# A change to a kernel

A Trainium2 kernel in raw Bass. Each change is traced through the code before it is run; then its result is given, and at the end why.

## The inputs

From the reference program:

~~~python
kernel_name = 'mk_seq_preln_d1_jaxref_r4_629980'
_drawn_inputs = setup_inputs
def setup_inputs(seed: int=0):
    np.random.seed(seed)
    _w = jnp.asarray
    def _L0_attn_setup():
        import jax, jax.numpy as jnp
        import numpy as np
        HID = 512
        HEADS = 16
        HD = HID // HEADS
        EPS = 1e-06
        def _heads(x, b, s):
            return x.reshape(b, s, HEADS, HD).transpose(0, 2, 1, 3)
        key = jax.random.key(seed)
        ks = jax.random.split(key, 9)
        s = 1.0 / np.sqrt(HID)
        return {'hidden_states': jax.random.normal(ks[0], (4, 1024, HID), jnp.float32), 'q_w': jax.random.normal(ks[1], (HID, HID), jnp.float32) * s, 'q_b': jnp.zeros((HID,), jnp.float32), 'k_w': jax.random.normal(ks[2], (HID, HID), jnp.float32) * s, 'k_b': jnp.zeros((HID,), jnp.float32), 'v_w': jax.random.normal(ks[3], (HID, HID), jnp.float32) * s, 'v_b': jnp.zeros((HID,), jnp.float32), 'o_w': jax.random.normal(ks[4], (HID, HID), jnp.float32) * s, 'o_b': jnp.zeros((HID,), jnp.float32)}
    _L0_attn_in = _L0_attn_setup()
    def _L0_ffn_setup():
        import math
        import jax, jax.numpy as jnp
        import numpy as np
        NUM_EXPERTS = 8
        TOP_K = 2
        CAP_FACTOR = 1.25
        D_MODEL = 512
        D_HIDDEN = 2048
        B, S = (4, 512)
        key = jax.random.key(seed)
        ks = jax.random.split(key, 6)
        x = jax.random.normal(ks[0], (B, S, D_MODEL), dtype=jnp.float32)
        gating_w = jax.random.normal(ks[1], (D_MODEL, NUM_EXPERTS), dtype=jnp.float32) * (1.0 / math.sqrt(D_MODEL))
        w1 = jax.random.normal(ks[2], (NUM_EXPERTS, D_MODEL, D_HIDDEN), dtype=jnp.float32) * (1.0 / math.sqrt(D_MODEL))
        b1 = jnp.zeros((NUM_EXPERTS, D_HIDDEN), dtype=jnp.float32)
        w2 = jax.random.normal(ks[3], (NUM_EXPERTS, D_HIDDEN, D_MODEL), dtype=jnp.float32) * (1.0 / math.sqrt(D_HIDDEN))
        b2 = jnp.zeros((NUM_EXPERTS, D_MODEL), dtype=jnp.float32)
        return {'x': x, 'gating_w': gating_w, 'w1': w1, 'b1': b1, 'w2': w2, 'b2': b2}
    _L0_ffn_in = _L0_ffn_setup()
    _d = {'L0_attn_hidden_states': _L0_attn_in['hidden_states'], 'L0_attn_q_w': _L0_attn_in['q_w'], 'L0_attn_q_b': _L0_attn_in['q_b'], 'L0_attn_k_w': _L0_attn_in['k_w'], 'L0_attn_k_b': _L0_attn_in['k_b'], 'L0_attn_v_w': _L0_attn_in['v_w'], 'L0_attn_v_b': _L0_attn_in['v_b'], 'L0_attn_o_w': _L0_attn_in['o_w'], 'L0_attn_o_b': _L0_attn_in['o_b'], 'L0_ffn_gating_w': _L0_ffn_in['gating_w'], 'L0_ffn_w1': _L0_ffn_in['w1'], 'L0_ffn_b1': _L0_ffn_in['b1'], 'L0_ffn_w2': _L0_ffn_in['w2'], 'L0_ffn_b2': _L0_ffn_in['b2']}
    _x0 = _d['L0_attn_hidden_states']
    _d['L0_attn_hidden_states'] = jax.random.normal(jax.random.fold_in(jax.random.key(seed), 1), (4, 1024, 512), dtype=_x0.dtype)
    del _x0
    return _d
def setup_inputs(seed=0):
    import zlib
    import numpy as np
    out = dict(_drawn_inputs(seed))
    spreads = {'L0_attn_q_b': (0.0, 0.685),
     'L0_attn_k_b': (0.0, 0.8),
     'L0_attn_v_b': (0.0, 0.1),
     'L0_attn_o_b': (0.0, 0.1),
     'L0_ffn_b1': (0.0, 0.1),
     'L0_ffn_b2': (0.0, 0.1)}
    factors = {'L0_attn_q_w': 3.376}
    for name, (base, spread) in spreads.items():
        noise = np.random.default_rng([zlib.crc32(name.encode()), seed]).standard_normal(out[name].shape)
        drawn = base * np.exp(spread * noise) if base else spread * noise
        out[name] = jnp.asarray(drawn.astype(out[name].dtype))
    for name, factor in factors.items():
        out[name] = (out[name] * factor).astype(out[name].dtype)
    return out
~~~

## The kernel

This version passes the check below. Parts that the changes do not touch are left out, as marked.

~~~python
from contextlib import ExitStack
import concourse.bass as bass
from concourse import mybir
F32 = mybir.dt.float32
F32R = mybir.dt.float32r
I32 = mybir.dt.int32
ALU = mybir.AluOpType
ACT = mybir.ActivationFunctionType
AX = mybir.AxisListType
P = 128
HEAD_DIM = 32
LN_EPS = 1e-5
# ... lines 13 to 18 left out
def moe_block(nc, x_in, wq_t, bq, wk_t, bk, wv_t, bv, wo_t, bo, gate_w, w1, b1, w2, b2, out):
    B, S, D = x_in.shape
    E, _, HID = w1.shape
    T = B * S
    NT = S // P
    NTILES = B * NT
    KC = D // P
    G = KC
    HPG = P // HEAD_DIM
    CAP = T * TOP_K * CAPACITY_NUM // (E * CAPACITY_DEN)
    STRIDE = CAP + P
    SLOTS = E * STRIDE
    BT = 4
    TT = BT * P
    MC = HID // P
    PAIRS = MC // 2
    HB = S // 512
    R = NT * E
# ... lines 37 to 48 stand in the diff
        def sb(name, shape, dt=F32, scope=ctx):
            return scope.enter_context(nc.sbuf_tensor(name, shape, dt))
        def sem(name):
            return ctx.enter_context(nc.semaphore(name))
        low = [ctx.enter_context(nc.psum_tensor(f"bank{i}", [P, 512], F32)) for i in range(2)]
        pair_v = ctx.enter_context(nc.psum_tensor("pair_v", [P, 1024], F32))
        pair_o = ctx.enter_context(nc.psum_tensor("pair_o", [P, 1024], F32))
        high = [ctx.enter_context(nc.psum_tensor(f"bank{i}", [P, 512], F32)) for i in (6, 7)]
        bank = low + [pair_v[:, 0:512], pair_v[:, 512:1024], pair_o[:, 0:512], pair_o[:, 512:1024]] + high
        ident = sb("ident", [P, P])
# ... lines 59 to 70 left out
        tab_s = sb("tab_s", [P, BT, 2])
        pa = ExitStack()
        sa = lambda name, shape, dt=F32: sb(name, shape, dt, pa)
        whi, wlo = {}, {}
        DE = D + E
        whi["k"], wlo["k"] = sa("wk_hi", [P, KC, D], F32R), sa("wk_lo", [P, KC, D], F32R)
        whi["v"], wlo["v"] = sa("wv_hi", [P, KC, DE], F32R), sa("wv_lo", [P, KC, DE], F32R)
        xt_hi = sa("xt_hi", [P, KC, S], F32R)
# ... lines 79 to 84 stand in the diff
        vx = sa("vx", [P, 2, G, P + 1])
        qe = sa("qe", [P, 512])
        bkb = sa("bkb", [P, D])
        bvb = sa("bvb", [P, D])
        kvb = sa("kvb", [P, G, P])
        qp = sa("qp", [P, QSLOTS, KC, 512])
        whi["o"], wlo["o"] = sa("wo_hi", [P, KC, DE], F32R), sa("wo_lo", [P, KC, DE], F32R)
        xb = sa("xb", [P, XRING, D])
# ... lines 93 to 106 left out
        gw = sa("gw", [P, KC, 2 * E])
        bot = sa("bot", [P, KC])
# ... lines 109 to 149 left out
        n_ = sem
        x_landed = [n_(f"x_landed{i}") for i in range(XRING)]
        r_landed = [n_(f"r_landed{i}") for i in range(RRING)]
        st_landed = [n_(f"st_landed{i}") for i in range(4)]
        small_landed = n_("small_landed")
        const_done, const_set, mask_cut = n_("const_done"), n_("const_set"), n_("mask_cut")
        ones_set = n_("ones_set")
        dconst_done, tab_zeroed, base_zeroed = n_("dconst_done"), n_("tab_zeroed"), n_("base_zeroed")
        zrow_stored = n_("zrow_stored")
        tab_stored = n_("tab_stored")
# ... lines 160 to 165 stand in the diff
        v_full, v_read, v_done = n_("v_full"), n_("v_read"), n_("v_done")
        kv_acc = n_("kv_acc")
        ks_done, kvb_done, kvd_done = n_("ks_done"), n_("kvb_done"), n_("kvd_done")
        q_full, qm_done, qe_done, qp_done = n_("q_full"), n_("qm_done"), n_("qe_done"), n_("qp_done")
        bq_ready = n_("bq_ready")
        num_full, z_read, z_rec, at_done = n_("num_full"), n_("z_read"), n_("z_rec"), n_("at_done")
        o_full, x1_done = n_("o_full"), n_("x1_done")
        x1_stored = [n_(f"x1_stored{i}") for i in range(2)]
# ... lines 174 to 177 left out
        gw_landed, gw_hi, gw_lo = n_("gw_landed"), n_("gw_hi"), n_("gw_lo")
        gwb_done = n_("gwb_done")
        wot_full, wot_read = n_("wot_full"), n_("wot_read")
# ... lines 181 to 186 left out
        cum_read, rec_done = n_("cum_read"), n_("rec_done")
# ... lines 188 to 190 left out
        early_done = n_("early_done")
        xg_cleared = n_("xg_cleared")
        pb = ExitStack()
        W = P + HPG
        V0, O0 = 244, 260
        KV0 = (254, 0)
        Z0 = 272
        CUM0 = 256
# ... lines 199 to 204 stand in the diff
        KVD = NT + KV
        ROUTE = NT + OUT
        STEPS = NTILES + OUT
        TAIL = NTILES + KV + 1
        FRESH = TAIL - OUT
        Z_MOVES = NTILES - NT
        GATES = 9
        LOGITS, GATE_VALUES, CHOICES, COUNTS, POSITIONS, RECORDS = ((0, 0, 1), (1, 1, 2), (1, 1, 3), (2, 2, 4), (2, 2, 5),
# ... lines 213 to 216 left out
        EARLY_TABLE = (EARLY_BATCHES - 1) * NT + ROUTE + LANDED
# ... lines 218 to 223 left out
        def tile_at(t, lag):
            v = t - lag
            return v if 0 <= v < NTILES else None
# ... lines 227 to 229 left out
        def routed_at(t, steps):
            for b in range(B - 1):
                if t == NT * b + ROUTE + steps[b]:
                    return b
            return None
        def cum_bank(b):
            return bank[0][:, 0:2 * R] if b < B - 1 else bank[3][:, CUM0:CUM0 + 2 * R]
        def z_cols(v):
            return bank[5][:, Z0:Z0 + W] if v < Z_MOVES else bank[3][:, 0:W]
# ... lines 239 to 244 stand in the diff
        planned, plan_ready = n_("planned"), n_("plan_ready")
        def carry(eng):
            eng.sem_inc(carrier, 1)
        def tiles_of(eng, e):
            n = eng.value_load(plan[0:1, slice(e, e + 1) if isinstance(e, int) else bass.ds(e, 1)],
                               min_val=0, max_val=64 * (TPE * E + 1) + 63)
            return (n >> 4) & 3, (n >> 2) & 3, n & 3, n >> 6
        def matrix_half(m, half):
            return stage[:, m % 2, 1024 * half:1024 * (half + 1)].rearrange("p (c d) -> p c d", c=KC // 2)
# ... lines 254 to 295 left out
        h_bank = bank[1:3]
        et_bank = bank[3:5]
        y_bank = [bank[i] for i in (0, 5, 6, 7)]
# ... lines 299 to 305 left out
        block = ctx.enter_context(nc.Block())
        @block.sync
        def _(sp):
            def load_x(v):
                if v >= XRING:
                    sp.wait_ge(xn_done, v - XRING + 1)
                sp.dma_start(xb[:, v % XRING, :], xrows[v // NT, v % NT]).then_inc(x_landed[v % XRING], 16)
            def load_residual(v):
# ... lines 314 to 321 stand in the diff
                    sp.wait_ge(st_lo, 2 * (m - 1))
                for half in range(2):
                    load_half(m, w, half)
            def store_rows(v):
                sp.wait_ge(x1_done, v + 1)
                sp.dma_start(out_t[v // NT, v % NT], x1[:, v % 2, :]).then_inc(x1_stored[v % 2], 16)
            def store_normed(v):
                sp.wait_ge(x1n_done, v + 1)
                sp.dma_start(normed_t[v // NT, v % NT], x1n[:, v % 2, :]).then_inc(x1n_stored[v % 2], 16)
            def store_pads():
                sp.wait_ge(dconst_done, 3)
                zeros = zrow[:].unsqueeze(1).to_broadcast([P, PAD // P, D])
                sp.dma_start(normed[T:T + PAD, :].rearrange("(r p) d -> p r d", p=P), zeros).then_inc(zrow_stored, 16)
                sp.dma_start(out[T:T + PAD, :].rearrange("(r p) d -> p r d", p=P), zeros).then_inc(zrow_stored, 16)
                sp.dma_start(table[0:SLOTS, :].rearrange("(p s) c -> p s c", p=P), tabinit[:]).then_inc(tab_stored, 16)
# ... lines 337 to 343 stand in the diff
            load_matrix(1, wk_t)
            load_x(2)
            sp.dma_start(bkb[:], bk.partition_broadcast(P)).then_inc(small_landed, 16)
# ... lines 347 to 353 stand in the diff
            def load_w1(e, j):
                w1v = w1[e] if isinstance(e, int) else w1[bass.ds(e, 1)].rearrange("a d h -> (a d) h")
                sp.dma_start(w1_raw[:, :, 256 * j:256 * (j + 1)],
                             w1v[:, 256 * j:256 * (j + 1)].rearrange("(c p) h -> p c h", p=P)) \
                    .then_inc(w1_landed[j], 16)
            def load_w2(e, j):
                w2v = w2[e] if isinstance(e, int) else w2[bass.ds(e, 1)].rearrange("a h d -> (a h) d")
                sp.dma_start(w2_raw[:, 2 * j:2 * j + 2, :],
                             w2v[256 * j:256 * (j + 1), :].rearrange("(c p) d -> p c d", p=P)) \
                    .then_inc(w2_landed[j], 16)
            def load_b2(e):
# ... lines 365 to 370 stand in the diff
                    load_matrix(3, wo_t)
                    with nc.allow_non_contiguous_dma(reason="biases laid out by partition"):
                        sp.dma_start(b1_all[:], b1.rearrange("e (c p) -> p e c", p=P)).then_inc(b1_landed, 16)
                if t == 6:
                    store_pads()
                if tile_at(t, RESIDUAL - 1) is not None:
                    load_residual(t - RESIDUAL + 1)
                if tile_at(t, OUT) is not None:
                    store_rows(t - OUT)
# ... lines 380 to 385 stand in the diff
                    load_w1(0, EARLY_LOADS[t])
                if t == EARLY_W2:
                    sp.wait_ge(num_full, NTILES - NT)
                    load_w2(0, 0)
                    load_b2(0)
            sp.wait_ge(num_full, NTILES)
            load_w2(0, 1)
            store_normed(NTILES - 2)
# ... lines 394 to 403 left out
            sp.wait_ge(plan_ready, 1)
            with sp.Fori(0, E - 1) as e:
                _, _, extra, before = tiles_of(sp, e)
                g = before + extra
                for s in range(1, MC + LAG, 2):
                    if s < MC:
                        sp.wait_ge(h_full, MC * g + s + 1)
                        carry(sp)
                        load_w1(e + 1, s // 2)
                    if s > LAG:
                        sp.wait_ge(mm2_done, MC * g + s - LAG + 1 + 4)
                        carry(sp)
                        load_w2(e + 1, s // 2 - 1)
                sp.wait_ge(y_set, BT * (g + 1))
                carry(sp)
                load_b2(e + 1)
        @block.gpsimd
        def _(pool):
            nc.gpsimd.memset(ident[:], 0.0).then_inc(const_set, 1)
# ... lines 423 to 434 left out
            nc.gpsimd.affine_select(out=ident[:], in_=ident[:], compare_op=ALU.not_equal, fill=1.0, base=0,
# ... lines 436 to 450 left out
            def load_table(e, t):
                at_ = (slice(e, e + 1) if isinstance(e, int) else bass.ds(e, 1),
                       slice(t, t + 1) if isinstance(t, int) else bass.ds(t, 1))
# ... lines 454 to 498 left out
            def norm_scale_2(v, part):
                one = slice(v, v + 1)
# ... lines 501 to 510 left out
            for t in range(STEPS):
                v = tile_at(t, RESIDUAL)
                if v is not None:
                    if v == 0:
                        pool.wait_ge(small_landed, 80)
# ... lines 516 to 524 left out
                for part in range(4):
                    b = batch_at(t, ROUTE + SCATTERS[part])
# ... lines 527 to 530 left out
                v = tile_at(t, STATS)
                if v is not None:
                    one = slice(v, v + 1)
                    norm_scale(v, mv_done, mv[:, v, 1:2], ve[:, one], rstd[:, one], ve_done, rstd_done)
                    nc.gpsimd.tensor_tensor(std[:, one], ve[:, one], rstd[:, one], ALU.mult).then_inc(std_done, 1)
                b = batch_at(t, ROUTE + LANDED)
# ... lines 537 to 582 left out
        def _(act):
            def matrix_hi(m, half):
                act.wait_ge(st_landed[2 * (m % 2) + half], 16 * (m // 2 + 1))
                nc.scalar.activation(whi[MATRICES[m]][:, 2 * half:2 * half + 2, 0:D], matrix_half(m, half), ACT.Copy) \
                    .then_inc(st_hi, 1)
            act.sem_inc(h32_done, 2)
            def split_hi(src, dst, done):
                nc.scalar.activation(dst, src[:].rearrange("p (c t) -> p c t", c=KC), ACT.Copy).then_inc(done, 1)
# ... lines 591 to 598 left out
            def rows_hi(g, k):
                act.wait_ge(et_full, KC * g + k + 2)
                src = h_bank[k % 2] if isinstance(g, int) and g == 0 else et_bank[k % 2]
                nc.scalar.activation(et_hi[:, k, :], src[:], ACT.Copy).then_inc(et_split_hi, 1)
# ... lines 603 to 607 left out
            def b1_load(e, before):
                src = b1_all[:, e, :] if isinstance(e, int) else b1_all[:, bass.ds(e, 1), :].rearrange("p a c -> p (a c)")
                act.wait_ge(h32_done, MC * before + 2)
                carry(act)
                nc.scalar.activation(b1_cur[:], src, ACT.Copy).then_inc(b1_copied, 1)
# ... lines 613 to 630 left out
            def tile_end(e, g, split, last):
# ... lines 632 to 642 left out
                    w1_split(e + 1, 6)
                relu(g + 1, 1)
                if split:
                    w2_split(e + 1, 5)
                    w1_split(e + 1, 7)
                relu(g + 1, 2)
                if split:
                    w2_split(e + 1, 6)
# ... lines 651 to 656 stand in the diff
            def normalize_x1(v):
                act.wait_ge(shift2_done, v + 1)
                if v >= 2:
                    act.wait_ge(x1n_stored[v % 2], 16 * (v // 2))
                nc.scalar.activation(x1n[:, v % 2, :], x1[:, v % 2, :], ACT.Identity, scale=rstd2[:, v:v + 1],
                                     bias=shift2[:, v:v + 1]).then_inc(x1n_done, 1)
            def variance_x1(v):
                act.wait_ge(mean2_done, v - FRESH + 1)
                nc.scalar.activation(xb[:, 0, :], x1[:, v % 2, :], ACT.Square, scale=-1.0, bias=mv2[:, v, 0:1],
                                     accum_out=mv2[:, v, 1:2]).then_inc(mv2_done, 1)
            for t in range(STEPS):
# ... lines 668 to 671 left out
                v = tile_at(t, VK)
                if v is not None:
                    act.wait_ge(v_full, v + 1)
                    if v >= 2:
                        act.wait_ge(kv_acc, v - 1)
                    nc.scalar.activation(vx[:, v % 2, :, 0:P],
                                         pair_v[:, V0:V0 + D].rearrange("p (g c) -> p g c", g=G), ACT.Copy)
                    nc.scalar.activation(lgx[:, v, :], pair_v[:, V0 + D:V0 + DE], ACT.Copy).then_inc(v_read, 1)
                    act.wait_ge(v_read, v + 1)
                    nc.scalar.activation(pair_v[:, 512:V0 + DE], zrow[:, 0:V0 + DE - 512], ACT.Copy).then_inc(v_done, 1)
                if t == MATRIX_STEPS[0]:
# ... lines 683 to 692 stand in the diff
                    nc.scalar.activation(whi["v"][:, :, D:DE], gw[:, :, 0:E], ACT.Copy).then_inc(gw_hi, 1)
                for m_ in range(1, KC):
                    if t == MATRIX_STEPS[m_]:
                        matrix_hi(m_, 0)
                        matrix_hi(m_, 1)
                if t == GATES:
                    for c in range(KC - 1):
                        gate_turned(c)
                if t == GATES + 1:
                    gate_turned(KC - 1)
                if t == GATES + 2:
                    act.wait_ge(wog_full, 1)
                    nc.scalar.activation(whi["o"][:, :, D:DE],
                                         bank[6][:, 0:KC * E].rearrange("p (c e) -> p c e", e=E), ACT.Copy).then_inc(wog_hi, 1)
                v = tile_at(t, TURN_A)
                if v is not None:
# ... lines 709 to 711 left out
                    split_hi(bank[7], at_hi[:, v % 2], att_hi_done)
# ... lines 713 to 717 left out
                if t == EARLY_TABLE + 1:
                    act.wait_ge(q_full, N_ATT)
                    act.wait_ge(kvd_done, 2 * B)
                    nc.scalar.activation(xg[:], zrow[:].unsqueeze(1).to_broadcast([P, BT, D]), ACT.Copy).then_inc(xg_cleared, 1)
                v = tile_at(t, VK)
                if v is not None:
                    act.wait_ge(kt_done, v + 1)
                    if v >= 1:
                        act.wait_ge(kp_done, v)
# ... lines 727 to 732 stand in the diff
                    if r == 0:
                        act.wait_ge(bq_ready, 2)
                    else:
                        act.wait_ge(qp_done, r)
                    nc.scalar.activation(qe[:], bank[1][:], ACT.Relu, scale=-1.0, bias=bq_neg[:, r % KC:r % KC + 1]) \
                        .then_inc(qm_done, 1)
                    act.wait_ge(qm_done, r + 1)
                    nc.scalar.activation(qe[:], qe[:], ACT.Exp, scale=-1.0).then_inc(qe_done, 1)
                for k in EARLY_TURN.get(t, ()):
                    rows_hi(0, k)
                if t in EARLY_W1:
                    act.wait_ge(q_full, N_ATT)
# ... lines 745 to 784 left out
        def _(dve):
# ... lines 786 to 810 left out
            def matrix_lo(m, half):
                two = slice(2 * half, 2 * half + 2)
                dve.wait_ge(st_hi, 2 * m + half + 1)
                ve_.tensor_tensor(wlo[MATRICES[m]][:, two, 0:D], matrix_half(m, half),
                                  whi[MATRICES[m]][:, two, 0:D].bitcast(F32), ALU.subtract).then_inc(st_lo, 1)
            def split_lo(src, dst, hi, done):
                ve_.tensor_tensor(dst, src[:].rearrange("p (c t) -> p c t", c=KC), hi.bitcast(F32),
                                  ALU.subtract).then_inc(done, 1)
            def w1_lo_part(e, j):
                dve.wait_ge(w1_split_hi, PAIRS * e + j + 1)
                cols = slice(256 * j, 256 * (j + 1))
                ve_.tensor_tensor(w1_lo[:, :, cols], w1_raw[:, :, cols], w1_hi[:, :, cols].bitcast(F32),
                                  ALU.subtract).then_inc(w1_ready, 1)
            def w2_lo_part(e, j):
                dve.wait_ge(w2_split_hi, PAIRS * e + j + 1)
                two = slice(2 * j, 2 * j + 2)
                ve_.tensor_tensor(w2_lo[:, two, :], w2_raw[:, two, :], w2_hi[:, two, :].bitcast(F32),
                                  ALU.subtract).then_inc(w2_ready, 1)
            def rows_lo(g, k):
                dve.wait_ge(et_split_hi, KC * g + k + 1)
                src = h_bank[k % 2] if isinstance(g, int) and g == 0 else et_bank[k % 2]
                ve_.tensor_tensor(et_lo[:, k, :], src[:], et_hi[:, k, :].bitcast(F32), ALU.subtract) \
# ... lines 833 to 859 left out
            def tile_end(e, g, split, last):
# ... lines 861 to 869 left out
                    w1_lo_part(e + 1, 6)
                hidden(g + 1, 1)
                if split:
                    w2_lo_part(e + 1, 5)
                    w1_lo_part(e + 1, 7)
                hidden(g + 1, 2)
                if split:
                    w2_lo_part(e + 1, 6)
# ... lines 878 to 886 stand in the diff
            def statistics(v):
                dve.wait_ge(x_landed[v % XRING], 16 * (v // XRING + 1))
                if v >= 2:
                    dve.wait_ge(xn_done, v - 1)
                ve_.bn_stats(stats[:, v % 2, :], xb[:, v % XRING, :]).then_inc(stats_done, 1)
                dve.wait_ge(stats_done, v + 1)
                ve_.bn_aggr(mv[:, v, :], stats[:, v % 2, :]).then_inc(mv_done, 1)
            def state(b):
                dve.wait_ge(kv_acc, NT * (b + 1))
                acc = [bank[3 + r][:, KV0[r]:KV0[r] + 2 * (P + 1)].rearrange("p (g c) -> p g c", g=2) for r in range(2)]
# ... lines 897 to 935 left out
            def keys(v):
# ... lines 937 to 939 left out
                ve_.tensor_tensor(kt[:], bank[1][:], bkb[:], ALU.add).then_inc(kt_done, 1)
# ... lines 941 to 946 left out
            def queries_mapped(r):
                dve.wait_ge(qe_done, r + 1)
                half = r // KC
                if half >= QSLOTS:
                    dve.wait_ge(num_full, 4 * (half - QSLOTS + 1))
                ve_.scalar_tensor_tensor(out=qp[:, q_slot(half), r % KC, :], in0=bank[1][:],
                                         scalar=bq_one[:, r % KC:r % KC + 1], in1=qe[:], op0=ALU.add,
                                         op1=ALU.max).then_inc(qp_done, 1)
            def attention(v):
                dve.wait_ge(num_full, v + 1)
                sides = ((bank[6][:, 0:(G - 1) * W], slice(0, G - 1)), (z_cols(v), slice(G - 1, G)))
                for src, gs in sides:
                    ve_.tensor_scalar(zi[:, 0, gs, :], src.rearrange("p (g c) -> p g c", c=W)[:, :, P:W], Z_EPS,
# ... lines 960 to 967 left out
                for src, gs in sides:
                    ng = gs.stop - gs.start
                    ins = ve_.tensor_tensor(
                        at[:, v % 2, P * gs.start:P * gs.stop].rearrange("p (g h c) -> p g h c", h=HPG, c=HEAD_DIM),
                        src.rearrange("p (g c) -> p g c", c=W)[:, :, 0:P].rearrange("p g (h c) -> p g h c", h=HPG),
                        zi[:, 1, gs, :].unsqueeze(3).to_broadcast([P, ng, HPG, HEAD_DIM]), ALU.mult)
                ins.then_inc(at_done, 1)
            PARTS = (6, 6, 8, 6, 6)
            def stepper(b, part):
                k = [sum(PARTS) * b + sum(PARTS[:part]), 0]
                def step(ins):
                    k[1] += 1
                    ins.then_inc(route, 1)
# ... lines 981 to 987 left out
            def route_logits(b):
                step, k = stepper(b, 0)
                tiles = slice(NT * b, NT * (b + 1))
# ... lines 991 to 1025 left out
            def route_positions(b):
# ... lines 1027 to 1033 left out
                ve_.tensor_tensor(pos[:].rearrange("p t e -> p e t"),
                                  cum_bank(b)[:, 0:R].rearrange("p (t e) -> p e t", e=E), base[:, :, 0:NT],
                                  ALU.add).then_inc(cum_read, 1)
                dve.wait_ge(cum_read, b + 1)
# ... lines 1038 to 1044 left out
            def route_records(b):
# ... lines 1046 to 1048 left out
                both = lambda c: m[:, c:c + 2, :]
                step(ve_.tensor_tensor(tmp[:], pos[:].unsqueeze(1).to_broadcast([P, 2, NT, E]), oh[:], ALU.mult))
                step(ve_.tensor_reduce(both(SA), tmp[:], AX.X, ALU.add))
                step(ve_.tensor_scalar(both(VA), both(SA), float(CAP), float(SLOTS), ALU.is_ge, ALU.mult))
                step(ve_.tensor_tensor(both(SA), both(SA), both(VA), ALU.add))
                step(ve_.scalar_tensor_tensor(out=slot_i[:, b % 2], in0=both(I1), scalar=float(STRIDE), in1=both(SA),
                                              op0=ALU.mult, op1=ALU.add))
                step(ve_.tensor_tensor(rec[:, b % 2, :, :, 1], both(G1),
                                       col(WS).unsqueeze(1).to_broadcast([P, 2, NT]), ALU.mult))
# ... lines 1058 to 1069 stand in the diff
                    ve_.tensor_tensor(wlo["v"][:, :, D:DE], gw[:, :, 0:E], whi["v"][:, :, D:DE].bitcast(F32),
                                      ALU.subtract).then_inc(gw_lo, 1)
                if t == GATES:
                    dve.wait_ge(small_landed, 80)
                    ve_.tensor_tensor(gw[:, :, E:2 * E], gw[:, :, 0:E], bot[:].unsqueeze(2).to_broadcast([P, KC, E]),
                                      ALU.mult).then_inc(gwb_done, 1)
                if t == GATES + 2:
                    dve.wait_ge(wog_hi, 1)
                    ve_.tensor_tensor(wlo["o"][:, :, D:DE], bank[6][:, 0:KC * E].rearrange("p (c e) -> p c e", e=E),
                                      whi["o"][:, :, D:DE].bitcast(F32), ALU.subtract).then_inc(wog_lo, 1)
                    ve_.tensor_copy(gate_sums[:], bank[6][:, KC * E:KC * E + 2 * E]).then_inc(sums_read, 1)
                    dve.wait_ge(sums_read, 1)
                if t == QUERY - 1:
                    dve.wait_ge(small_landed, 80)
                    ve_.tensor_scalar(bq_neg[:], bqt[:], -1.0, None, ALU.mult).then_inc(bq_ready, 1)
                    ve_.tensor_scalar(bq_one[:], bqt[:], 1.0, None, ALU.add).then_inc(bq_ready, 1)
                v = tile_at(t, NUM)
                if v is not None and t >= TAIL:
                    attention(v)
                v = tile_at(t, OUT)
                if v is not None and t < TAIL:
                    residual(v)
                v = tile_at(t, VK)
                if v is not None:
# ... lines 1094 to 1099 stand in the diff
                    split_lo(bank[7], at_lo[:, v % 2], at_hi[:, v % 2], att_lo_done)
                v = tile_at(t, OUT)
                if v is not None:
                    if t >= TAIL:
                        residual(v)
                    else:
                        statistics_x1(v)
# ... lines 1107 to 1112 stand in the diff
                b = batch_at(t, KVD - 1)
                if b is not None:
                    state(b)
                v = tile_at(t, NORM)
                if v is not None:
                    normalize_x(v)
                if t == MATRIX_STEPS[0] - 1:
                    matrix_lo(0, 0)
                v = tile_at(t, STATS)
# ... lines 1122 to 1136 left out
                r = tile_at(t, QUERY)
# ... lines 1138 to 1163 left out
            def planning(ins):
                k[0] += 1
                ins.then_inc(planned, 1)
# ... lines 1167 to 1218 left out
        def _(pe):
# ... lines 1220 to 1222 left out
            def warm(times, cols=P):
                for _ in range(times):
                    mm_(bank[6][0:cols, 0:cols], ones[:, 0:cols], ones[:, 0:cols], start=True, stop=True)
# ... lines 1226 to 1229 left out
            def product(out_, left, right, n, first=True, last=True, matrix=None, shared=False, begun=None):
                for c in range(n):
                    if matrix is not None and c % 2 == 0:
                        pe.wait_ge(st_lo, 2 * matrix + c // 2 + 1)
                    lh, ll = left(c)
                    rh, rl = right(c)
                    ins = mm_(out_, lh, rh, start=(first and c == 0), stop=False, skip_group_check=shared)
                    if begun is not None and c == 0:
                        ins.then_inc(begun, 1)
# ... lines 1239 to 1247 stand in the diff
                    for h in range(BT):
                        pe.wait_ge(gathered[h], 16 * (g + 1))
                pe.wait_ge(et_ready, KC * g + k0 + 1)
                for k in (k0, k0 + 1):
                    for h in range(BT):
                        ins = nc.tensor.transpose(et_bank[k % 2][:, P * h:P * (h + 1)], xg[:, h, P * k:P * (k + 1)],
                                                  ident[:])
                    ins.then_inc(et_full, 1)
            def rows_turned_early(k):
# ... lines 1257 to 1263 left out
                for h in range(BT):
                    ins = nc.tensor.transpose(h_bank[k % 2][:, P * h:P * (h + 1)], xg[:, h, P * k:P * (k + 1)], ident[:])
                ins.then_inc(et_full, 1)
            def first_layer(e, g, s, blocks):
# ... lines 1268 to 1272 left out
                cols = slice(P * s, P * (s + 1))
                product(h_bank[s % 2][:, 0:P * blocks], lambda k: (w1_hi[:, k, cols], w1_lo[:, k, cols]),
                        lambda k: (et_hi[:, k, 0:P * blocks], et_lo[:, k, 0:P * blocks]), KC).then_inc(h_full, 1)
            def second_layer(e, g, n, blocks):
# ... lines 1277 to 1282 left out
                for h in Y_ORDER[BT - blocks:]:
                    toks = slice(P * h, P * (h + 1))
                    idle = y_full if n == MC - 1 and signals == 0 and blocks < BT else None
                    ins = product(y_bank[h][:], lambda k: (h_hi[:, n % 4, toks], h_lo[:, n % 4, toks]),
# ... lines 1287 to 1289 left out
                    if n == MC - 1 and signals <= 2:
                        ins.then_inc(y_full, 1)
                ins.then_inc(mm2_done, 1)
            def tile(e, g, blocks):
                for s in range(MC + LAG):
                    if s < MC:
                        first_layer(e, g, s, blocks)
                    if s == TURN:
                        rows_turned(g + 1, 0)
                    if s >= LAG:
                        second_layer(e, g, s - LAG, blocks)
                    if s == MC:
                        rows_turned(g + 1, 2)
            def counts(b):
                pe.wait_ge(cnt_done, b + 1)
                c2 = cnt[:].rearrange("p t e -> p (t e)")
                mm_(cum_bank(b)[:, 0:R], upper[:], c2, start=True, stop=True)
                mm_(cum_bank(b)[:, R:2 * R], ones[:], c2, start=True, stop=True).then_inc(cum_full, 1)
            def gate_turn(c):
                if c == 0:
# ... lines 1310 to 1316 stand in the diff
                for c in range(KC):
                    for k in range(KC):
                        mm_(bank[6][:, E * c:E * (c + 1)], wot[:, c, P * k:P * (k + 1)], gw[:, k, 0:E], start=(k == 0),
                            stop=(k == KC - 1))
                for k in range(KC):
                    ins = mm_(bank[6][:, KC * E:KC * E + 2 * E], ones[:], gw[:, k, :], start=(k == 0), stop=(k == KC - 1))
                ins.then_inc(wog_full, 1)
            def attention_rows(t):
                v = tile_at(t, TURN_A)
                if v is not None:
# ... lines 1327 to 1329 left out
                    turn(bank[7], at[:, v % 2, :]).then_inc(att_full, 1)
            def sums(t):
                v = tile_at(t, NUM)
                if v is not None:
                    b = v // NT
                    half = v // 4
                    pe.wait_ge(kvd_done, 2 * (b + 1))
                    pe.wait_ge(qp_done, KC * (half + 1))
# ... lines 1338 to 1343 left out
                    for g in range(G):
                        q_ = qp[:, q_slot(half), g, P * (v % 4):P * (v % 4 + 1)]
                        dst = bank[6][:, W * g:W * (g + 1)] if g < G - 1 else z_cols(v)
                        ins = mm_(dst, q_, kvd[:, b % 2, g, :], start=True, stop=True)
                    ins.then_inc(num_full, 1)
            warm(2)
            warm(7, 1)
            for t in range(STEPS):
                v = tile_at(t, VK)
# ... lines 1353 to 1355 left out
                if v is not None:
                    toks = slice(P * (v % NT), P * (v % NT + 1))
                    rows_ = lambda k: (xt_hi[:, k, toks], xt_lo[:, k, toks])
                    pe.wait_ge(xt_lo_done, v + 1)
# ... lines 1360 to 1364 left out
                if v is not None:
                    b = batch_at(t, KVD)
                    if b is not None:
                        pe.wait_ge(kvb_done, G * (b + 1))
                    if v == 0:
                        pe.wait_ge(gw_lo, 1)
                        pe.wait_ge(half_zeroed, 2)
                    product(pair_v[:, 512:V0 + DE], rows_,
# ... lines 1373 to 1385 stand in the diff
                if t == GATES + 1:
                    gate_turn(KC - 1)
                if t == GATES + 2:
                    gate_products()
                if t >= TAIL:
                    sums(t)
                    attention_rows(t)
                v = tile_at(t, OUT)
# ... lines 1394 to 1409 left out
                v = tile_at(t, VK)
                if v is not None:
                    r = tile_at(t - 1, QUERY)
                    if r is not None:
                        pe.wait_ge(qp_done, r + 1)
                    elif v >= 1:
                        pe.wait_ge(kt_done, v)
                    product(bank[1][:], rows_, lambda k: (whi["k"][:, k, :], wlo["k"][:, k, :]), KC,
                            matrix=1 if v == 0 else None).then_inc(k_full, 1)
                b = routed_at(t, COUNTS)
                if b is not None:
                    pe.wait_ge(xt_lo_done, min(NTILES, t - TURN_X + 1))
                    counts(b)
                if t < TAIL:
                    attention_rows(t)
                    sums(t)
                if t == NTILES + OUT - 1:
                    first_layer(0, 0, 1, BT)
                v = tile_at(t, KV)
                if v is not None:
                    i = v % NT
                    pe.wait_ge(kp_done, v + 1)
                    pe.wait_ge(v_done, min(NTILES, t - VK + 1))
# ... lines 1433 to 1437 left out
                    for g in range(G):
                        first = KV0[g // 2] + (P + 1) * (g % 2)
                        dst = bank[3 + g // 2][:, first:first + P + 1]
                        ins = mm_(dst, kp[:, v % 2, P * g:P * (g + 1)], vx[:, v % 2, g, :],
                                  start=(i == 0 and g % 2 == 0), stop=(i == NT - 1), skip_group_check=True)
                    ins.then_inc(kv_acc, 1)
                r = tile_at(t, QUERY)
                if r is not None:
                    o, h = r % KC, (r // KC) % HB
                    pe.wait_ge(st_lo, 6)
                    pe.wait_ge(xt_lo_done, 4 * (r // KC) + 4)
# ... lines 1449 to 1451 left out
                    product(bank[1][:], lambda k: (whi["q"][:, k, P * o:P * (o + 1)], wlo["q"][:, k, P * o:P * (o + 1)]),
                            lambda k: (xt_hi[:, k, 512 * h:512 * (h + 1)], xt_lo[:, k, 512 * h:512 * (h + 1)]),
                            KC).then_inc(q_full, 1)
# ... lines 1455 to 1458 left out
            for s in range(2, MC + LAG):
                if s < MC:
                    first_layer(0, 0, s, BT)
                if s == EARLY_NEXT:
                    pe.wait_ge(cum_read, B)
# ... lines 1464 to 1480 left out
def kernel(**inputs):
# ... lines 1482 to 1487 left out
    for name in [f"L0_attn_{n}" for n in _INS] + [f"L0_ffn_{n}" for n in _FFN]:
# ... lines 1489 to 1493 left out
        args.append(nc.dram_tensor(f"{name}_dram", a.shape, _mybir.dt.from_np(a.dtype), kind="ExternalInput").ap())
    x = inputs["L0_attn_hidden_states"]
    b, s, d = x.shape
    out = nc.dram_tensor("out_dram", (b * s + PAD, d), _mybir.dt.float32, kind="ExternalOutput").ap()
# ... lines 1498 to 1500 left out
~~~

## The check

Each version is built for the chip and then run in the instruction-level simulator with its race detector on. The run must end, and the outputs must be finite and agree with the reference within bounds. A version can fail by a data race, a semaphore race, a deadlock, NaN or inf, wrong values, a read of memory that it has not written, or a refusal by the build. The simulator fills memory that was never written with NaN and refuses most reads of bytes that still belong to an earlier tile.

## Change 1, to the kernel above

~~~diff
--- before.py
+++ after.py
@@ -37,12 +37,14 @@
     TPE = 3
     XRING = 4
     RRING = 3
+    QUADS = 4
     QSLOTS = 3
     assert CAP == 10 * P and SLOTS % PAD_SLOTS == 0 and D == 512 and HB == 2 and NT == 8
     xrows = x_in.rearrange("b (t p) d -> b t p d", p=P)
     out_t = out[0:T, :].rearrange("(b t p) d -> b t p d", b=B, p=P)
     normed = nc.dram_tensor("normed", [T + PAD, D], F32).ap()
     normed_t = normed[0:T, :].rearrange("(b t p) d -> b t p d", b=B, p=P)
+    x_quads = nc.dram_tensor("x_quads", [NTILES, QUADS * P * P], F32).ap()
     table = nc.dram_tensor("slot_table", [SLOTS + PAD_SLOTS, 2], F32).ap()
     ctx = ExitStack()
     with ctx:
@@ -79,6 +81,7 @@
         xt_lo = sa("xt_lo", [P, KC, S], F32R)
         whi["q"], wlo["q"] = sa("wq_hi", [P, KC, D], F32R), sa("wq_lo", [P, KC, D], F32R)
         xn = sa("xn", [P, 2, D])
+        x32 = sa("x32", [P, D])
         kt = sa("kt", [P, D])
         ke = sa("ke", [P, D])
         kp = sa("kp", [P, 2, D])
@@ -160,6 +163,8 @@
         st_hi, st_lo = n_("st_hi"), n_("st_lo")
         stats_done, mv_done, ve_done, rstd_done = n_("stats_done"), n_("mv_done"), n_("ve_done"), n_("rstd_done")
         xn_done, bo_added = n_("xn_done"), n_("bo_added")
+        x_sent, x_back = [n_(f"x_sent{i}") for i in range(2)], [n_(f"x_back{i}") for i in range(2)]
+        x_turned = n_("x_turned")
         xt_full, xt_hi_done, xt_lo_done = n_("xt_full"), n_("xt_hi_done"), n_("xt_lo_done")
         att_full, att_hi_done, att_lo_done = n_("att_full"), n_("att_hi_done"), n_("att_lo_done")
         k_full, kt_done, km_done, ke_done, kp_done = n_("k_full"), n_("kt_done"), n_("km_done"), n_("ke_done"), n_("kp_done")
@@ -199,6 +204,8 @@
         QC = HB * KC
         N_ATT = B * QC
         MATRICES = "vkqo"
+        BY_FOURS = "vkq"
+        X_QUADS = 6
         MATRIX_STEPS = (2, 2, 5, 8)
         STATS, NORM, TURN_X, VK, KV, QUERY = 0, 1, 2, 3, 4, 6
         RESIDUAL, NUM, TURN_A, OUT = 13, 13, 14, 15
@@ -239,6 +246,8 @@
         wot = qp[:, 0]
         def turn_bank(c):
             return bank[(5, 6, 7, 5)[c]]
+        def chunk(row, k):
+            return row.rearrange("p (i k) -> p k i", k=KC)[:, k]
         def q_slot(half):
             return (half + 1) % QSLOTS
         carrier = n_("carrier")
@@ -314,8 +323,19 @@
                 if v >= RRING:
                     sp.wait_ge(x1_done, v - RRING + 1)
                 sp.dma_start(xr[:, v % RRING, :], xrows[v // NT, v % NT]).then_inc(r_landed[v % RRING], 16)
+            def x_done(v):
+                return 16 * ((v - X_QUADS) // 2 + 1)
+            def send_x(v):
+                sp.wait_ge(xn_done, v + 1)
+                sp.dma_start(x_quads[v].rearrange("(b p r) -> p b r", b=QUADS, p=P),
+                             xn[:, v % 2, :].rearrange("p (b r) -> p b r", b=QUADS)).then_inc(x_sent[v % 2], 16)
+            def return_x(v):
+                sp.wait_ge(x_sent[v % 2], x_done(v))
+                sp.dma_start(xn[:, v % 2, :], x_quads[v].rearrange("(p d) -> p d", p=P)).then_inc(x_back[v % 2], 16)
             def load_half(m, w, half):
-                sp.dma_start(matrix_half(m, half), w[256 * half:256 * (half + 1), :].rearrange("(c p) d -> p c d", p=P)) \
+                by_fours = w.rearrange("(p c) d -> p c d", c=KC)[:, 2 * half:2 * half + 2, :]
+                in_turn = w[256 * half:256 * (half + 1), :].rearrange("(c p) d -> p c d", p=P)
+                sp.dma_start(matrix_half(m, half), by_fours if MATRICES[m] in BY_FOURS else in_turn) \
                     .then_inc(st_landed[2 * (m % 2) + half], 16)
             def load_matrix(m, w):
                 if m >= 2:
@@ -337,7 +357,7 @@
                 sp.dma_start(table[SLOTS:SLOTS + PAD_SLOTS, :].rearrange("(p s) c -> p s c", p=P), padinit[:]) \
                     .then_inc(tab_stored, 16)
             load_x(0)
-            sp.dma_start(gw[:, :, 0:E], gate_w.rearrange("(c p) e -> p c e", p=P)).then_inc(gw_landed, 16)
+            sp.dma_start(gw[:, :, 0:E], gate_w.rearrange("(p c) e -> p c e", c=KC)).then_inc(gw_landed, 16)
             load_half(0, wv_t, 0)
             load_x(1)
             load_half(0, wv_t, 1)
@@ -347,7 +367,7 @@
             sp.dma_start(bvb[:], bv.partition_broadcast(P)).then_inc(small_landed, 16)
             sp.dma_start(bob[:], bo.partition_broadcast(P)).then_inc(small_landed, 16)
             with nc.allow_non_contiguous_dma(reason="512 biases"):
-                sp.dma_start(bot[:], bo.rearrange("(c p) -> p c", p=P)).then_inc(small_landed, 16)
+                sp.dma_start(bot[:], bo.rearrange("(p c) -> p c", c=KC)).then_inc(small_landed, 16)
                 sp.dma_start(bqt[:], bq.rearrange("(c p) -> p c", p=P)).then_inc(small_landed, 16)
             load_x(3)
             load_matrix(2, wq_t)
@@ -365,6 +385,8 @@
                 b2v = b2[e:e + 1, :] if isinstance(e, int) else b2[bass.ds(e, 1), :]
                 sp.dma_start(b2_cur[:], b2v.rearrange("a d -> (a d)").partition_broadcast(P)).then_inc(b2_landed, 16)
             for t in range(1, STEPS):
+                if t - 1 in range(X_QUADS, NTILES):
+                    send_x(t - 1)
                 if tile_at(t, -3) is not None:
                     load_x(t + 3)
                 if t == 4:
@@ -380,6 +402,8 @@
                 for lag, tiles in ((OUT + 1, range(0, FRESH)), (OUT + 2, range(FRESH, NTILES))):
                     if t - lag in tiles:
                         store_normed(t - lag)
+                if t - 1 in range(X_QUADS, NTILES):
+                    return_x(t - 1)
                 if t == NTILES + VK:
                     sp.wait_ge(k_full, NTILES)
                 if t in EARLY_LOADS:
@@ -651,6 +675,10 @@
                 relu(g + 1, 3)
                 if split:
                     w2_split(e + 1, 7)
+            def x_hi(src, v):
+                if v >= 8:
+                    act.wait_ge(q_full, KC * (v // 4 - 1))
+                split_hi(src, xt_hi[:, :, P * (v % NT):P * (v % NT + 1)], xt_hi_done)
             def gate_turned(c):
                 act.wait_ge(wot_full, c + 1)
                 nc.scalar.activation(wot[:, c, :], turn_bank(c)[:], ACT.Copy).then_inc(wot_read, 1)
@@ -683,10 +711,9 @@
                     matrix_hi(0, 0)
                 v = tile_at(t, TURN_X)
                 if v is not None:
-                    act.wait_ge(xt_full, v + 1)
-                    if v >= 8:
-                        act.wait_ge(q_full, KC * (v // 4 - 1))
-                    split_hi(bank[0], xt_hi[:, :, P * (v % NT):P * (v % NT + 1)], xt_hi_done)
+                    if v < X_QUADS:
+                        act.wait_ge(xt_full, v + 1)
+                        x_hi(bank[0], v)
                 if t == MATRIX_STEPS[0]:
                     matrix_hi(0, 1)
                     act.wait_ge(gw_landed, 16)
@@ -727,6 +754,10 @@
                     nc.scalar.activation(ke[:], kt[:], ACT.Relu, scale=-1.0).then_inc(km_done, 1)
                     act.wait_ge(km_done, v + 1)
                     nc.scalar.activation(ke[:], ke[:], ACT.Exp, scale=-1.0).then_inc(ke_done, 1)
+                v = tile_at(t, TURN_X)
+                if v is not None and v >= X_QUADS:
+                    act.wait_ge(x_turned, v - X_QUADS + 1)
+                    x_hi(x32, v)
                 r = tile_at(t, QUERY)
                 if r is not None:
                     act.wait_ge(q_full, r + 1)
@@ -878,9 +909,12 @@
                 hidden(g + 1, 3)
                 if split:
                     w2_lo_part(e + 1, 7)
+            def quads_turned(dst, src):
+                return ve_.transpose(dst.rearrange("p (k i a) -> p k a i", k=KC, a=QUADS),
+                                     src.rearrange("p (a j k) -> p k a j", a=QUADS, k=KC))
             def normalize_x(v):
                 dve.wait_ge(rstd_done, v + 1)
-                if v >= 2:
+                if 2 <= v < X_QUADS + 2:
                     dve.wait_ge(xt_full, v - 1)
                 ve_.tensor_scalar(xn[:, v % 2, :], xb[:, v % XRING, :], mv[:, v, 0:1], rstd[:, v:v + 1],
                                   ALU.subtract, ALU.mult).then_inc(xn_done, 1)
@@ -1058,12 +1092,17 @@
                 ids = tok_id[:, b * NT:(b + 1) * NT].unsqueeze(1).to_broadcast([P, 2, NT])
                 ve_.tensor_copy(rec[:, b % 2, :, :, 0].bitcast(I32), ids).then_inc(rec_done, 1)
                 assert k[1] == PARTS[4], k[1]
+            def x_lo(src, v):
+                cols = slice(P * (v % NT), P * (v % NT + 1))
+                dve.wait_ge(xt_hi_done, v + 1)
+                split_lo(src, xt_lo[:, :, cols], xt_hi[:, :, cols], xt_lo_done)
+            def x_rows_turned(v):
+                dve.wait_ge(x_back[v % 2], 16 * ((v - X_QUADS) // 2 + 1))
+                quads_turned(x32[:], xn[:, v % 2, :]).then_inc(x_turned, 1)
             for t in range(STEPS):
                 v = tile_at(t, TURN_X)
-                if v is not None:
-                    cols = slice(P * (v % NT), P * (v % NT + 1))
-                    dve.wait_ge(xt_hi_done, v + 1)
-                    split_lo(bank[0], xt_lo[:, :, cols], xt_hi[:, :, cols], xt_lo_done)
+                if v is not None and v < X_QUADS:
+                    x_lo(bank[0], v)
                 if t == MATRIX_STEPS[0]:
                     matrix_lo(0, 1)
                     dve.wait_ge(gw_hi, 1)
@@ -1094,6 +1133,9 @@
                     if v == 0:
                         dve.wait_ge(small_landed, 80)
                     keys(v)
+                v = tile_at(t, TURN_X)
+                if v is not None and v >= X_QUADS:
+                    x_rows_turned(v)
                 v = tile_at(t, TURN_A)
                 if v is not None:
                     dve.wait_ge(att_hi_done, v + 1)
@@ -1107,6 +1149,9 @@
                 v = tile_at(t, VK)
                 if v is not None:
                     keys_mapped(v)
+                v = tile_at(t, TURN_X)
+                if v is not None and v >= X_QUADS:
+                    x_lo(x32, v)
                 v = tile_at(t, NUM)
                 if v is not None and t < TAIL:
                     attention(v)
@@ -1239,9 +1284,10 @@
                     mm_(out_, lh, rl, start=False, stop=False, skip_group_check=shared)
                     ins = mm_(out_, ll, rh, start=False, stop=(last and c == n - 1), skip_group_check=shared)
                 return ins
-            def turn(dst, src):
+            def turn(dst, src, by_fours=False):
                 for c in range(KC):
-                    ins = nc.tensor.transpose(dst[:, P * c:P * (c + 1)], src[:, P * c:P * (c + 1)], ident[:])
+                    ins = nc.tensor.transpose(dst[:, P * c:P * (c + 1)],
+                                              chunk(src, c) if by_fours else src[:, P * c:P * (c + 1)], ident[:])
                 return ins
             def rows_turned(g, k0):
                 if k0 == 0:
@@ -1310,7 +1356,7 @@
                     pe.wait_ge(st_lo, 8)
                 if c == KC - 1:
                     pe.wait_ge(wot_read, 1)
-                turn(turn_bank(c), matrix_half(3, c // 2)[:, c % 2, :]).then_inc(wot_full, 1)
+                turn(turn_bank(c), matrix_half(3, c // 2)[:, c % 2, :], True).then_inc(wot_full, 1)
             def gate_products():
                 pe.wait_ge(wot_read, KC)
                 pe.wait_ge(gwb_done, 1)
@@ -1373,13 +1419,13 @@
                             lambda k: (whi["v"][:, k, 512 - V0:DE], wlo["v"][:, k, 512 - V0:DE]), KC, first=False,
                             shared=True).then_inc(v_full, 1)
                 v = tile_at(t, TURN_X)
-                if v is not None:
+                if v is not None and v < X_QUADS:
                     pe.wait_ge(xn_done, v + 1)
                     if t > ROUTE + COUNTS[0]:
                         pe.wait_ge(cum_read, (t - ROUTE - COUNTS[0] - 1) // NT + 1)
                     if v >= 1:
                         pe.wait_ge(xt_lo_done, v)
-                    turn(bank[0], xn[:, v % 2, :]).then_inc(xt_full, 1)
+                    turn(bank[0], xn[:, v % 2, :], True).then_inc(xt_full, 1)
                 if t == GATES:
                     for c in range(KC - 1):
                         gate_turn(c)
~~~

### Trace

**Step 1. The hunks in order.**
- Constant `QUADS = 4`. New DRAM tensor `x_quads` [32, 65536].
- New SBUF `x32` [P, 512] F32, 2 KiB per partition.
- Semaphores `x_sent[2]`, `x_back[2]`, `x_turned`.
- `BY_FOURS = "vkq"`, `X_QUADS = 6`; view helper `chunk`.
- SP: `send_x`, `return_x`; `load_half` picks rows 4p+c for v, k, q.
- `gate_w` and `bo` (into `bot`) are loaded as (p c).
- SP loop: `send_x(t-1)` first, `return_x(t-1)` after the stores, for tiles 6..31.
- ACT: `x_hi`; tiles 0..5 keep their early place with `bank[0]`, tiles 6..31 read `x32` after the keys' Exp.
- DVE: `quads_turned`; `normalize_x` waits for `xt_full` only for 2 <= v < 8; `x_lo` and `x_rows_turned`; for tiles 6..31 `x_lo` moves from the head of the step to after `keys_mapped`.
- PE: `turn` gains `by_fours`; `gate_turn` uses it; the x turn runs only for v < 6.

**Step 2. Do the feature orders agree?** `chunk(row, k)` takes columns 4i+k, so partition i of chunk k holds feature 4i+k. `by_fours` puts weight row 4p+c at partition p, chunk c, and `gw` does the same. The v, k, q and gate products therefore sum over matching rows. `wo` stays in natural row order, matching attention rows, which `turn(bank[7], at...)` turns without `by_fours`. In `gate_turn`, output feature 4i+k lands at partition i of `wot[:, c, P*k:...]`, and `gw[:, k, 0:E]` holds that feature there. `bot` is (p c) too. These orders agree.

**Step 3. Does the DRAM bounce compute the same transpose?** Send: offset 16384b + 128p + r holds xn[p, 128b+r]. Return: partition 32q+i, column 128a+4j+k reads offset 16384q + 512i + 128a + 4j + k, which is token 4i+a, feature 128q+4j+k. The Trainium skill says the Vector engine transposes 32×32 blocks. Block (k, a) then writes partition 32q+j, column 128k+4i+a: feature 4(32q+j)+k at token 4i+a. This is exactly the layout that `split_hi` and `split_lo` read as "p (c t)". Each side has three free dims and SBUF operands. The helper's own dtype and shape checks are not printed.

**Step 4. Are the bytes of `xn` ordered?** Tile 6 uses slot 0. `send_x(6)` waits for `xn_done >= 7`, `return_x(6)` waits for `x_sent[0] >= 16`, and DVE waits for `x_back[0] >= 16`. Tile 8 asks for 32 on each. The next send in a slot follows normalization of the new tile, so only one DMA is in flight per semaphore. `normalize_x(8)` has lost its wait. In step 8, however, DVE runs `x_lo(x32, 6)` behind `xt_hi_done >= 7`; ACT raises that only after `x_turned >= 1`. The transpose has thus finished reading slot 0 before step 9. For v = 7 the wait is `xt_full >= 6`, and tiles 0..5 give six. The dropped waits are covered.

**Step 5. Is `x32` safe?** Tile 7's transpose follows `x_lo(x32, 6)` on the in-order DVE queue, and ACT's read of tile 6 completed through `xt_hi_done`. The reader of a new transpose on ACT waits for `x_turned`, and DVE's own read waits for ACT. No missing RAW wait here.

**Step 6. Can SP stop the loop?** At SP step t, `send_x(t-1)` waits for `xn_done >= t`. `load_x(t+3)` already needed `t+3-4+1 = t`. `return_x(t-1)` sits after `store_rows(t-15)`, whose x1 comes from DVE step t; the returned tile is wanted by DVE only in step t+1. SP alone adds no cycle through these waits.

**Step 7. Who waits for `xt_lo_done` while its producer has moved later?** PE, step t, for VK tile t-3: it asks for t-2, and tile t-3 was split in step t-1. That holds. QUERY r=4 at t=10 asks for 8; tile 7 is split in step 9. That holds.

The third waiter is beside the counts:
`pe.wait_ge(xt_lo_done, min(NTILES, t - TURN_X + 1))`, then `counts(b)`.
It asks for tile t-2, whose split is in the same step t. With ROUTE = 8+15 = 23 and COUNTS = (2, 2, 4), batch 0 is counted at t = 25. The wait value is min(32, 25-2+1) = 24, so tile 23 must be split.

**Step 8. What must happen before DVE splits tile 23?** In step 25 TURN_X gives v = 23 >= 6, so the early branch `if v is not None and v < X_QUADS` is not taken. DVE order now is: `keys(22)`, `x_rows_turned(23)`, then for TURN_A tile 25-14 = 11 `dve.wait_ge(att_hi_done, v + 1)`, i.e. 12, then the OUT work, `keys_mapped(22)`, and only then `x_lo(x32, 23)`.

`att_hi_done` reaches 12 when ACT runs `split_hi(bank[7], at_hi[:, v % 2], att_hi_done)` for tile 11. That reads the result of `turn(bank[7], at[:, v % 2, :]).then_inc(att_full, 1)`. ACT's wait lines just above this split are left out. If ACT waits for `att_full`, it is stuck too, and its `x_hi(x32, 23)` comes later in the same step, behind the same TURN_A block.

**Step 9. Can PE issue that turn first?** For t < TAIL = 32+4+1 = 37, PE runs in step 25: OUT work, K product of tile 22, `counts(0)` with its wait, and only afterwards `if t < TAIL: attention_rows(t); sums(t)`. The turn of tile 11 belongs to `attention_rows(25)`, behind the wait for 24.

The circle closes:
- PE waits for `xt_lo_done >= 24` before turning attention tile 11.
- ACT needs that turn before `att_hi_done` = 12, and its `x_hi(x32, 23)` is queued behind.
- DVE waits for `att_hi_done >= 12` ahead of `x_lo(x32, 23)`, which would give the 24th increment.

Could another increment fill in? `xt_lo_done` is raised only by `x_lo`, once per tile; tiles 0..22 give 23. Before the change this split stood at the head of DVE's step and ACT's x split preceded TURN_A, so tile 23 was split before either waited for attention. If ACT had no `att_full` wait, it would read an unfinished turn, which would be a race the passing version already had. The passing check rules that out.

**Step 10. Remaining places.** At t = 33 batch 1 asks for min(32, 32) = 32, tile 31, with TURN_A tile 19: the same circle, never reached. `x32` adds 2 KiB, and the SBUF total cannot be formed from the printed lines.

**Step 11. Weighing.** Layout, slots and DMA order hold. The cycle at step 25 does not depend on timing, since each of the three queues is blocked in program order. A build refusal over the transpose operands or space is a smaller possibility. The forecast is a deadlock, with PE stuck at the `xt_lo_done` wait before `counts(0)`.

Verdict before the run: it deadlocks (chance of passing: 4 in 100).

### Result

The version deadlocked.

~~~text
DeadlockException: Deadlock detected!
simulate(): machine quiescent with 18 timeline(s) still parked — deadlock:
  core 0 I-2210: parked on SemWait { wait: SyncWait { sync_type: semaphore, id: 137, ant_name: Some("att_full"), wait_mode: sem_ge_imm, wait_value: Some(12), wait_reg: None }, receive_overhead_ns: 4 }
  core 0 I-260: parked on SemWait { wait: SyncWait { sync_type: semaphore, id: 127, ant_name: Some("xn_done"), wait_mode: sem_ge_imm, wait_value: Some(25), wait_reg: None }, receive_overhead_ns: 0 }
  core 0 I-4082: parked on SemWait { wait: SyncWait { sync_type: semaphore, id: 138, ant_name: Some("att_hi_done"), wait_mode: sem_ge_imm, wait_value: Some(12), wait_reg: None }, receive_overhead_ns: 7 }
  core 0 I-7926: parked on SemWait { wait: SyncWait { sync_type: semaphore, id: 136, ant_name: Some("xt_lo_done"), wait_mode: sem_ge_imm, wait_value: Some(24), wait_reg: None }, receive_overhead_ns: 12 }
  core 0 I-878: parked on SemWait { wait: SyncWait { sync_type: semaphore, id: 166, ant_name: Some("mv2_done"), wait_mode: sem_ge_imm, wait_value: Some(11), wait_reg: None }, receive_overhead_ns: 35 }
[cut]
~~~

## Trying a fix

Steps 7 to 9 found it: `xt_lo_done` 24, `att_full` 12 and `att_hi_done` 12 are its three waits; the list is cut. The count wait guards `bank[0]`, whose last x tile is now 5. It needs only `X_QUADS` splits; this also frees batch 1.

~~~diff
--- before.py
+++ after.py
@@ -1465,5 +1465,5 @@
                 b = routed_at(t, COUNTS)
                 if b is not None:
-                    pe.wait_ge(xt_lo_done, min(NTILES, t - TURN_X + 1))
+                    pe.wait_ge(xt_lo_done, X_QUADS)
                     counts(b)
                 if t < TAIL:
~~~

Six splits cover every read of an x turn in `bank[0]`, and they end long before step 25, so PE reaches the turn of attention tile 11. Counts still wait for `cnt_done`. The x turns that waited for `cum_read` are gone, but batch 2 already came after the last turn in the passing version. The remaining risk is the later phase: `x32` shifts buffers in the scope `pa`, and memory reused early could race in left-out lines. Chance of passing: 77 in 100.

The patched version passed the check.

The run confirms that lowering this wait removes the deadlock, and it reports no race in the order that is left; the patched version was not run on a chip. The patch cures the fault: the DRAM bounce and the later x split stay. PE had already waited for six splits before the product of tile 5 at step 8, so the lowered wait adds no order of its own. The `cum_read` wait in the x turn can no longer run and could be removed.

## Why change 1 failed

The rule, from the code and the message: a queue runs in program order, so a wait must not stand before the work that its increment needs. Before the change DVE split tile t-2 at the head of the step, and ACT ran its x split before TURN_A, so the wait beside the counts was met without any attention work of that step. A chip would hang too; the Trainium skill's page on debugging hangs names an unsatisfiable set of semaphore waits as a cause of hangs.

The trace in hindsight. Steps 7 to 9 decided it, and they hold. Step 8 rested on an unprinted ACT wait, which the message showed. Step 6 cleared SP of adding a cycle; its parked wait for `xn_done` is a consequence of DVE's block. The layout and slot reasoning of steps 2 to 5 is supported by the patched version, which keeps all those lines and passes. The trace did not note that the `cum_read` wait in the x turn had become dead code: it needs t > 25, and v < 6 ends at step 7. The patched version has no wait in its place, and its run reports no race; what now keeps `counts(1)` behind the read of batch 0's counts in `bank[0]` rests on lines that are left out.

To carry over. When a change moves a semaphore's producer later within a loop step, list every wait on that semaphore, including ones that guard a buffer the producer no longer reads, and compare its position with each wait the producer now stands behind.
